# A change to a kernel

A Trainium2 kernel in raw Bass. Each change is traced through the code before it is run; then its result is given, and at the end why.

## The inputs

The reference program's inputs, by name, type and shape:

~~~text
L0_attn_x: float32 [4, 512, 128]
L0_attn_emb_weight: float32 [32, 16]
L0_attn_qkv_w: float32 [3072, 128]
L0_attn_o_w: float32 [128, 1024]
L0_ffn_router_w: float32 [160, 128]
L0_ffn_expert_bias: float32 [160]
L0_ffn_w_gate: float32 [160, 64, 128]
L0_ffn_w_down: float32 [160, 128, 64]
L0_ffn_w_gate_shared: float32 [64, 128]
L0_ffn_w_down_shared: float32 [128, 64]
L0_c: float32 [4, 128]
L0_wmod: float32 [128, 768]
~~~

## The kernel

This version passes the check below. Parts that the changes do not touch are left out, as marked.

~~~python
import math
from contextlib import ExitStack
import numpy as np
import concourse.bass as bass
from concourse import mybir
from concourse.alu_op_type import AluOpType as ALU
F32 = mybir.dt.float32
F32R = mybir.dt.float32r
ACT = mybir.ActivationFunctionType
AX = mybir.AxisListType
P = 128
B, S, D = 4, 512, 128
H, HD = 16, 64
NBUCKET, MAXDIST = 32, 128
E, I, TOPK = 160, 64, 8
ROUTED = 2.5
LN_EPS, SUM_EPS = 1e-5, 1e-9
T = B * S
QT = S // P
NT = T // P
HPAIRS = H // 2
UNITS = 2 * QT
EPAIRS = E // 2
STRIP = 2 * S - P
QKV = 3 * H * HD
HIGH, LOW = 0, 1
PASSES = ((HIGH, HIGH), (HIGH, LOW), (LOW, HIGH))
BANK_PROJ, BANK_S, BANK_T, BANK_O, BANK_Y = 0, 2, 4, 6, 7
BANK_ACC, BANK_G = 0, 4
DEPTH = 4
HALF = T // 2
ROUND = 2 * DEPTH
LAG = 3
def adaln_block(nc, x, emb, qkv_t, o_t, router_t, expert_bias, gate_t_in, down_t, gate_shared_t,
                down_shared_t, c_t, wmod, bucket_onehot, identity, out):
    G = HPAIRS * UNITS
# ... lines 37 to 39 left out
    comb_rows = nc.dram_tensor("comb_rows", [EPAIRS, 2, T], F32, kind="Internal").ap()
    ctx = ExitStack()
    with ctx:
        def sb(name, shape, dt=F32):
            return ctx.enter_context(nc.sbuf_tensor(name, shape, dt))
        def sem(name):
            return ctx.enter_context(nc.semaphore(name))
        ps = ctx.enter_context(nc.psum_tensor("ps", [P, 8, 512], F32))
        ident = sb("ident", [P, P])
# ... lines 49 to 51 left out
        hT = sb("hT", [P, B, 2, S], F32R)
        hcur = sb("hcur", [P, 2, S], F32R)
        strips = sb("strips", [P, H * STRIP])
        PT = sb("PT", [P, 2, 2 * QT * S])
        work = PT[:, :, :].rearrange("p a n -> p (a n)")
        qk = sb("qk", [P, 4, S], F32R)
        qkL = qk[:, 0:2, :]
        qkH = qk[:, 2:4, :]
        stack = sb("stack", [P, 2, 2, 2, S], F32R)
        k_low = sb("k_low", [P, 2, S], F32R)
# ... lines 62 to 67 stand in the diff
        rsum = sb("rsum", [P, UNITS])
        rinv = sb("rinv", [P, UNITS])
        modT = sb("modT", [P, 6, B])
        gate_t = sb("gate_t", [P, 2, B])
        cT = sb("cT", [P, B])
        cS = sb("cS", [P, B])
        stats = sb("stats", [P, NT, 6])
# ... lines 75 to 80 stand in the diff
        ebias = sb("ebias", [P, 2])
        values = v_sb[:, :, :, :].rearrange("p a t n -> p (a t n)")
        onehot = work[0:NBUCKET, 0:2 * S]
        row_sb = work[0:H, 2 * S:4 * S]
        xn = work[:, 2048:4096].rearrange("p (n d) -> p n d", d=D)
        qkv_in = work[:, 4096:4096 + QKV]
        h_full = (prob[:, 0, :], work[:, 4096 + QKV:4096 + QKV + S], work[:, 4096 + QKV + S:8192],
                  prob[:, UNITS - 1, :])
# ... lines 89 to 101 stand in the diff
        w_in = strips[:, 12288:12288 + DEPTH * 2 * P].rearrange("p (r n) -> p r n", r=DEPTH)
        wT_flat = wT[:, :, :].rearrange("p a n -> p (a n)")
        w_parts = wT_flat[:, 0:DEPTH * 4 * P].rearrange("p (r m n) -> p r m n", r=DEPTH, m=2)
        silu = values.rearrange("p (a n) -> p a n", a=2)
        weighted = work[:, 0:4 * HALF].rearrange("p (a n) -> p a n", n=HALF)
# ... lines 107 to 112 stand in the diff
        sil_done, mod_mm = sem("sil_done"), sem("mod_mm")
        row_mm, row_out = sem("row_mm"), sem("row_out")
        grp_mm, grp_high, grp_used = sem("grp_mm"), sem("grp_high"), sem("grp_used")
        var_done, std_done, xn_done, full_done = sem("var_done"), sem("std_done"), sem("xn_done"), sem("full_done")
        dve_step, s_stats = sem("dve_step"), sem("new_stats")
        w_high, w_split = sem("w_high"), sem("w_split")
        s_qk, s_qkh, s_qkl = sem("qk_projected"), sem("qk_high"), sem("qk_low")
        s_stack = [[sem("stack_even0"), sem("stack_even1")], [sem("stack_odd0"), sem("stack_odd1")]]
        s_s, s_ttr, s_exp, s_t = sem("scores"), sem("biased"), sem("exped"), sem("transposed")
        s_ca, s_cd = sem("copied_by_act"), sem("copied_by_dve")
# ... lines 123 to 133 stand in the diff
        s_g, s_silu, s_mul, s_d = sem("gated"), sem("silu_done"), sem("weighted"), sem("down_done")
        s_hh, s_hl = sem("weighted_high"), sem("weighted_low")
        s_z, s_ztr, s_fin, s_out = sem("z_done"), sem("z_transposed"), sem("final"), sem("stored")
        QKV_STEPS = (0, 2, 4, 1, 3, 5)
        FIRST_ORDER = (0, 3, 1, 2)
        FIRST_BANKS = (BANK_S, BANK_O, BANK_Y, BANK_T + 1)
        X2_AHEAD = 1
        def copied(b, g):
            return (s_ca if g % 2 == 0 else s_cd), b * (G // 2) + (g // 2 + 1)
        def copy_unit(copy, n, u):
            head, qt = divmod(u, QT)
# ... lines 145 to 153 stand in the diff
        def _(sp):
            def load_x(batches, name):
                sp.dma_start(x_all[:, batches, :].rearrange("p b (t d) -> p b t d", d=D),
                             x[batches].rearrange("b (t p) d -> p b t d", p=P)).then_inc(ld[name], 16)
            def load_qkv(part):
                sp.dma_start(qkv_in.rearrange("p (n c) -> p n c", n=3)[:, :, part * 512:(part + 1) * 512],
                             qkv_t.rearrange("p (n c) -> p n c", n=3)[:, :, part * 512:(part + 1) * 512]
                             ).then_inc(ld[f"qkv{part}"], 16)
            load_x(slice(0, 1), "x0")
            sp.dma_start(emb_sb, emb).then_inc(ld["emb"], 16)
            sp.dma_start(onehot, bucket_onehot).then_inc(ld["onehot"], 16)
            sp.dma_start(cT[:, :], c_t).then_inc(ld["c"], 16)
            sp.dma_start(wmod_sb, wmod).then_inc(ld["wmod"], 16)
            sp.dma_start(ident[:, :], identity).then_inc(ld["ident"], 16)
# ... lines 168 to 170 left out
            sp.dma_start(bias_rows, row_sb).then_inc(ld["row"], 16)
            sp.wait_ge(ld["row"], 16)
            sp.wait_ge(mod_mm, 1)
            def load_strips(n):
                src = bass.AP(bias_rows.tensor, 2 * n * 2 * S, [[1, P], [2 * S, 2], [1, STRIP]])
                sp.dma_start(strip3[:, 2 * n:2 * n + 2, :], src).then_inc(ld[f"strips{n}"], 16)
# ... lines 177 to 211 left out
            sp.dma_start(ebias[:, 0:1], expert_bias[0:P, :]).then_inc(ld["small"], 16)
            sp.dma_start(ebias[0:E - P, 1:2], expert_bias[P:E, :]).then_inc(ld["small"], 16)
            for b in range(B - 1):
                for n in range(2, HPAIRS + 2):
                    if n == HPAIRS - 2:
                        sp.wait_ge(s_v, b * HPAIRS + HPAIRS)
                        sp.sem_inc(apart, 1)
                        sp.dma_start(hcur[:, :, :].bitcast(F32), hT[:, bass.ds(b + 1, 1), :, :].rearrange(
                            "p o l s -> p (o l) s").bitcast(F32)).then_inc(ld["hcur"], 16)
# ... lines 221 to 225 left out
            def load_weights(i, r):
                at = i * (DEPTH * P) + r * P
                sp.dma_start(w_in[:, r, 0:P], gate_t_in[:, bass.ds(at, P)]).then_inc(s_wi[r], 16)
                sp.dma_start(w_in[:, r, P:2 * P], down_t[bass.ds(at, P), :]).then_inc(s_wi[r], 16)
            def load_rows(i, r, tokens=slice(0, T), loaded=None):
                for half in range(2):
                    row = comb_rows[bass.ds(i * DEPTH + r, 1), half, tokens]
                    sp.dma_start(cb[half * I:(half + 1) * I, r, tokens], row.broadcast_to(
                        [I, tokens.stop - tokens.start])).then_inc(loaded or s_cb[r], 16)
# ... lines 235 to 252 stand in the diff
                    sp.sem_inc(apart, 1)
                    load_weights(i + 1, r)
                    sp.wait_ge(s_mul, i * ROUND + 2 * (r + 1))
                    sp.sem_inc(apart, 1)
                    load_rows(i + 1, r)
            for b in range(B):
                sp.wait_ge(s_fin, b + 1)
                sp.dma_start(out[b].rearrange("(t p) d -> p t d", p=P),
                             x_all[:, b, :].rearrange("p (t d) -> p t d", d=D)).then_inc(s_out, 16)
            sp.wait_ge(s_out, 16 * B)
        @block.tensor
        def _(pe):
            pe.wait_ge(ld["emb"], 16)
            pe.wait_ge(ld["onehot"], 16)
# ... lines 267 to 270 left out
            pe.wait_ge(ld["wmod"], 16)
            for j in range(6):
                last = nc.tensor.matmul(ps[:, BANK_O, j * B:(j + 1) * B], wmod_sb[:, j * D:(j + 1) * D], cS[:, :],
                                        start=True, stop=True)
            last.then_inc(mod_mm, 1)
            pe.wait_ge(ld["ident"], 16)
            def transpose_first(b):
                pe.wait_ge(xn_done, b + 1)
                for t in range(QT):
                    last = nc.tensor.transpose(ps[:, FIRST_BANKS[b], t * P:(t + 1) * P], xn[:, QT * b + t, :],
                                               ident[:, :])
                last.then_inc(grp_mm, 1)
            def project_qk(b, n):
# ... lines 284 to 290 left out
                for part in range(2):
                    for k, (a, m) in enumerate(PASSES):
                        last = nc.tensor.matmul(ps[:, BANK_PROJ + part, :],
# ... lines 294 to 296 left out
            def project_v(b, i):
                half, hp = i % 2, 2 * (i // 2) % HPAIRS
                pe.wait_ge(s_qkl, b * HPAIRS + max(i + 1, 2))
                for t in (2 * half, 2 * half + 1):
                    for k, (a, m) in enumerate(PASSES):
                        last = nc.tensor.matmul(
# ... lines 303 to 318 left out
            def transpose_probs(b, n, u):
# ... lines 320 to 323 left out
                for kb in range(QT):
                    last = nc.tensor.transpose(ps[:, BANK_T + u % 2, kb * P:(kb + 1) * P],
                                               prob[:, u, kb * P:(kb + 1) * P], ident[:, :])
                last.then_inc(s_t, 1)
            def attend(b, n, kb):
                if kb == 0:
                    for unit in (UNITS - 2, UNITS - 1):
                        pe.wait_ge(*copied(b, UNITS * n + unit))
                    pe.wait_ge(s_vc, b * HPAIRS + (2 * (n // 2) + 2))
                    if n >= 1:
                        pe.wait_ge(s_o, b * HPAIRS + n)
                for head in range(2):
                    last = nc.tensor.matmul(
# ... lines 337 to 340 left out
                if kb == QT - 1:
                    last.then_inc(s_pv, 1)
            def project_out(b, n):
                hp = n % HPAIRS
                pe.wait_ge(s_o, b * HPAIRS + (n + 1))
                if hp == 0:
                    pe.wait_ge(s_x2, b + (n // HPAIRS + X2_AHEAD))
                nc.tensor.matmul(ps[:, BANK_Y, :], woT[:, hp, :], oT[:, n % 2, :], start=hp == 0,
                                 stop=hp == HPAIRS - 1, skip_group_check=True).then_inc(s_ymm, 1)
            def transpose_y(b):
                pe.wait_ge(s_yg, b + 1)
# ... lines 352 to 357 stand in the diff
                if n >= 2:
                    attend(b, n - 2, 2)
                    attend(b, n - 2, 3)
# ... lines 361 to 384 left out
                scores(b, n, 6)
                scores(b, n, 7)
                if n == HPAIRS + 1:
# ... lines 388 to 393 stand in the diff
            pe.wait_ge(row_out, 2)
            pe.wait_ge(w_split, 2)
            pe.wait_ge(grp_used, 1)
# ... lines 397 to 402 left out
            pe.wait_ge(ld["ow"], 16)
# ... lines 404 to 408 left out
            attend(B - 1, HPAIRS - 2, 2)
            attend(B - 1, HPAIRS - 2, 3)
# ... lines 411 to 498 stand in the diff
                        last = nc.tensor.matmul(ps[:, bank + c, :], weights(a), rows(m, c), start=start and k == 0,
                                                stop=stop and k == 2, skip_group_check=True)
                return last
            def gate(i, k):
                r, half = divmod(k, 2)
                return product(BANK_G + 2 * half, lambda a: w_parts[:, r, a, 0:P],
                               lambda m, c: hT[:, 2 * half + c, m, :], True, True)
            def down(k, stop):
                k = k % ROUND
                r, half = divmod(k, 2)
                ring = (h_high, h_low)
                return product(BANK_ACC + 2 * half, lambda a: w_parts[:, r, a, P:2 * P],
                               lambda m, c: ring[m][:, k % 4, c * S:(c + 1) * S], False, stop)
            def round_of(i, first):
                for k in range(ROUND):
                    r, half = divmod(k, 2)
                    if half == 0:
# ... lines 516 to 528 stand in the diff
            for k in range(LAG, 0, -1):
                pe.wait_ge(s_hl, rounds * ROUND + 1 - k)
                down(-k, k <= 2).then_inc(s_d, 1)
            for b in range(B):
# ... lines 533 to 535 left out
                for t in range(QT):
                    last = nc.tensor.transpose(ps[:, BANK_G + b % 2, t * P:(t + 1) * P], hw[:, b, t * P:(t + 1) * P],
                                               ident[:, :])
                last.then_inc(s_ztr, 1)
        @block.scalar
        def _(act):
            act.wait_ge(ld["c"], 16)
            nc.scalar.activation(cS[:, :], cT[:, :], ACT.Silu).then_inc(sil_done, 1)
            def deviation(tiles, count):
                act.wait_ge(var_done, count)
                nc.scalar.activation(std[:, tiles], mv[:, tiles, 1], ACT.Sqrt).then_inc(std_done, 1)
            def qkv_high(part):
                act.wait_ge(ld[f"qkv{part}"], 16)
# ... lines 549 to 567 left out
            def exponential(b, n, u):
                act.wait_ge(s_ttr, b * G + (UNITS * n + u + 1))
                nc.scalar.activation(prob[:, u, :], prob[:, u, :], ACT.Exp, bias=nmax[:, u:u + 1],
                                     scale=-1.0, accum_out=rsum[:, u:u + 1]).then_inc(s_exp, 1)
            def copy_probs(b, n, u):
                act.wait_ge(s_t, b * G + (UNITS * n + u + 1))
                if u == 0 and n >= 2:
                    act.wait_ge(s_pv, b * HPAIRS + (n - 1))
                copy_unit(nc.scalar.copy, n, u).then_inc(s_ca, 1)
            def copy_v(b, i):
                act.wait_ge(s_v, b * HPAIRS + (i + 1))
                half = i % 2
# ... lines 580 to 610 left out
            nc.scalar.activation(cS[:, 0:1], cT[:, 0:1], ACT.Exp)
# ... lines 612 to 614 left out
            for b in range(B - 1):
                for n in range(2, HPAIRS + 2):
# ... lines 617 to 664 stand in the diff
            def round_of(i, first, final):
                for k in range(ROUND):
                    r, half = divmod(k, 2)
                    act.wait_ge(s_g, i * ROUND + (k + 1))
                    if not (first and k < 2):
# ... lines 670 to 682 stand in the diff
            round_of(rounds - 1, False, True)
            product_high(rounds, -1)
            for b in range(B):
                act.wait_ge(s_d, rounds * ROUND - (b < 2))
                nc.scalar.activation(hw[:, b, :], ps[:, BANK_ACC + b, :], ACT.Copy,
                                     scale=modT[:, 5, b:b + 1]).then_inc(s_z, 1)
        @block.gpsimd
        def _(pool):
            def normalise(b, n, u):
                if u % 2 == 0:
# ... lines 693 to 702 stand in the diff
            def then(ins):
                steps[0] += 1
                ins.then_inc(dve_step, 1)
                dve.wait_ge(dve_step, steps[0])
            def statistics(b):
                for t in range(QT):
                    last = nc.vector.bn_stats(stats[:, QT * b + t, :], x_all[:, b, t * D:(t + 1) * D])
                then(last)
                for t in range(QT):
                    last = nc.vector.bn_aggr(mv[:, QT * b + t, :], stats[:, QT * b + t, :])
                return last
            def add_eps(tiles):
                nc.vector.tensor_scalar_add(mv[:, tiles, 1], mv[:, tiles, 1], LN_EPS).then_inc(var_done, 1)
            def invert_deviation(tiles, count):
                dve.wait_ge(std_done, count)
                then(nc.vector.reciprocal(rstd[:, tiles], std[:, tiles]))
            def norm(b, dst):
                for n in range(QT * b, QT * (b + 1)):
                    last = nc.vector.tensor_scalar(dst[:, n, :], x_all[:, b, (n % QT) * D:(n % QT + 1) * D],
                                                   mv[:, n, 0:1], rstd[:, n:n + 1], ALU.subtract, ALU.mult)
                last.then_inc(xn_done, 1)
# ... lines 724 to 730 left out
            def modulate(n):
                b = FIRST_ORDER[n]
                dve.wait_ge(grp_mm, b + 1)
                nc.vector.tensor_scalar(h_full[b], ps[:, FIRST_BANKS[b], :], modT[:, 1, b:b + 1], modT[:, 0, b:b + 1],
                                        ALU.mult, ALU.add).then_inc(full_done, 1)
# ... lines 736 to 772 left out
            def add_bias(b, n, u):
# ... lines 774 to 783 left out
                at = strip3[:, 2 * (n % HPAIRS) + head, qt * P:qt * P + S]
# ... lines 785 to 789 left out
            def copy_probs(b, n, u):
                dve.wait_ge(s_t, b * G + (UNITS * n + u + 1))
                if u == 1 and n >= 2:
                    dve.wait_ge(s_pv, b * HPAIRS + (n - 1))
                copy_unit(nc.vector.tensor_copy, n, u).then_inc(s_cd, 1)
            def invert_sums(b, n, u):
                g = UNITS * n + u
                dve.wait_ge(s_exp, b * G + (g + 2))
                if n >= 1:
                    dve.wait_ge(s_prob, b * G + (g - UNITS + 2))
                nc.vector.reciprocal(rinv[:, u:u + 2], rsum[:, u:u + 2]).then_inc(s_rinv, 1)
            def copy_o(b, n):
# ... lines 802 to 804 left out
                nc.vector.tensor_copy(oT[:, n % 2, :], ps[:, BANK_O, :]).then_inc(s_o, 1)
            def gate_y(b):
                dve.wait_ge(s_ymm, b * HPAIRS + HPAIRS)
                nc.vector.tensor_scalar(yT[:, :], ps[:, BANK_Y, :], modT[:, 2, bass.ds(b, 1)], None,
                                        ALU.mult).then_inc(s_yg, 1)
            def new_statistics(b):
                dve.wait_ge(s_x2, b + (1 + X2_AHEAD))
                for t in range(QT):
                    last = nc.vector.bn_stats(
                        stats[:, bass.ds(b * QT + t, 1), :].rearrange("p o k -> p (o k)"),
                        x_all[:, bass.ds(b, 1), t * D:(t + 1) * D].rearrange("p o d -> p (o d)"))
                last.then_inc(s_stats, 1)
            def update_x(b):
# ... lines 818 to 823 stand in the diff
                if n == 0:
                    first_low(1)
# ... lines 826 to 836 left out
                if n == 0:
                    modulate(2)
                    modulate(3)
# ... lines 840 to 845 stand in the diff
                    gate_y(b)
                if n == 0:
                    qkv_low(3)
                    qkv_low(4)
# ... lines 850 to 855 stand in the diff
                    first_low(2)
                    first_low(3)
                copy_probs(b, n, 3)
# ... lines 859 to 864 stand in the diff
            invert_deviation(slice(QT, NT), 2)
            for b in range(1, B):
                norm(b, xn)
            modulate(1)
# ... lines 869 to 873 left out
                    pair(b, n)
            for n in range(2, HPAIRS):
# ... lines 876 to 894 stand in the diff
                banks = PROBS[b]
                probs = [ps[:, banks + t // 2, (t % 2) * E:(t % 2 + 1) * E] for t in range(QT)]
                dve.wait_ge(s_back, b + 1)
                for t in range(QT):
                    last = nc.vector.max(top8[:, first + t, :], probs[t])
                then(last)
                sums, scales = tsum[:, 0, tiles], tsum[:, 1, tiles]
                def replace(t):
                    return nc.vector.match_replace(comb[:, first + t, :], top8[:, first + t, :], probs[t], 0.0)
                nc.vector.tensor_reduce(sums, top8[:, tiles, :], AX.X, ALU.add).then_inc(dve_step, 1)
                replace(0)
                dve.wait_ge(dve_step, steps[0] + 1)
                nc.vector.tensor_scalar_add(sums, sums, SUM_EPS).then_inc(dve_step, 1)
                replace(1)
                dve.wait_ge(dve_step, steps[0] + 2)
                nc.vector.reciprocal(scales, sums).then_inc(dve_step, 1)
                replace(2)
                dve.wait_ge(dve_step, steps[0] + 3)
                nc.vector.tensor_scalar(scales, scales, ROUTED, None, ALU.mult).then_inc(dve_step, 1)
                steps[0] += 4
                then(replace(3))
                nc.vector.tensor_tensor(comb[:, tiles, :].rearrange("p (k n) e -> p k (n e)", k=2),
# ... lines 917 to 931 stand in the diff
                                        ALU.subtract).then_inc(s_w, 1)
            def product_low(i, k):
                dve.wait_ge(s_hh, i * ROUND + (k + 1))
                nc.vector.tensor_tensor(h_low[:, k % 4, :], weighted[:, k % 4, :], h_high[:, k % 4, :].bitcast(F32),
                                        ALU.subtract).then_inc(s_hl, 1)
# ... lines 937 to 945 stand in the diff
                        dve.wait_ge(s_hl, i * ROUND + (k - 3))
                    nc.vector.tensor_tensor(weighted[:, k % 4, :], silu[:, k % 2, :],
                                            cb[:, r, half * HALF:(half + 1) * HALF], ALU.mult).then_inc(s_mul, 1)
                    if not (first and k == 0):
                        product_low(i, k - 1)
                    if half == 1 and not (final and r >= DEPTH - 2):
                        weights_low(i + (r + 2) // DEPTH, (r + 2) % DEPTH)
# ... lines 953 to 959 stand in the diff
            round_of(rounds - 1, False, True)
            product_low(rounds, -1)
            for b in range(B):
                dve.wait_ge(s_ztr, b + 1)
                nc.vector.tensor_tensor(x_all[:, b, :], x_all[:, b, :], ps[:, BANK_G + b % 2, :],
                                        ALU.add).then_inc(s_fin, 1)
def bucket_table():
    half = NBUCKET // 2
# ... lines 968 to 979 left out
_LAYOUT = {
# ... lines 981 to 987 left out
    "L0_ffn_w_down": lambda w: w.transpose(0, 2, 1).reshape(E * I, D),
# ... lines 989 to 991 left out
    "L0_wmod": None,
}
# ... lines 994 to 1000 stand in the diff
    given += [("bucket_onehot", bucket_table()), ("identity", np.eye(P, dtype=np.float32))]
    for name, a in given:
        arrays[f"in_{name}"] = a
        args.append(nc.dram_tensor(f"in_{name}", a.shape, mybir.dt.from_np(a.dtype), kind="ExternalInput").ap())
    out = nc.dram_tensor("out_block", (B, S, D), F32, kind="ExternalOutput").ap()
# ... lines 1006 to 1008 left out
~~~

## The check

Each version is built for the chip and then run in the instruction-level simulator with its race detector on. The run must end, and the outputs must be finite and agree with the reference within bounds. A version can fail by a data race, a semaphore race, a deadlock, NaN or inf, wrong values, a read of memory that it has not written, or a refusal by the build. The simulator fills memory that was never written with NaN and refuses most reads of bytes that still belong to an earlier tile.

## Change 1, to the kernel above

~~~diff
--- before.py
+++ after.py
@@ -62,6 +62,7 @@
         kLow = (k_low[:, :, :], hT[:, 0, :, :])
         v_sb = sb("v_sb", [P, 2, QT, 4 * HD])
         prob = sb("prob", [P, UNITS, S])
+        xn2 = sb("xn2", [P, NT, D])
         oT = sb("oT", [P, 2, S])
         yT = sb("yT", [P, S])
         nmax = sb("nmax", [P, UNITS])
@@ -75,6 +76,7 @@
         mv = sb("mv", [P, NT, 2])
         std = sb("std", [P, NT])
         rstd = sb("rstd", [P, NT])
+        minus_half = sb("minus_half", [P, QT])
         routerT = sb("routerT", [P, E])
         wgsT = sb("wgsT", [P, I])
         wdsT = sb("wdsT", [I, D])
@@ -89,13 +91,12 @@
         wmod_sb = strips[:, 0:6 * D]
         emb_sb = strips[0:NBUCKET, 6 * D:6 * D + H]
         strip3 = strips[:, :].rearrange("p (h n) -> p h n", h=H)
-        h2 = work[:, 0:2048].rearrange("p (c s) -> p c s", c=B)
-        xn2 = work[:, 2048:4096].rearrange("p (n d) -> p n d", d=D)
+        h2 = xn2[:, :, :].rearrange("p (b t) d -> p b (t d)", b=B)
         top8 = work[:, 6656:6784].rearrange("p (n k) -> p n k", k=TOPK)
         tsum = sb("tsum", [P, 2, NT])
-        comb = strips[:, 0:NT * E].rearrange("p (n e) -> p n e", e=E)
-        probsT = strips[:, NT * E:NT * E + T]
-        probsT2 = strips[0:E - P, NT * E + T:NT * E + 2 * T]
+        comb = work[:, 4096:4096 + NT * E].rearrange("p (n e) -> p n e", e=E)
+        probsT = prob[:, UNITS - B:UNITS, :]
+        probsT2 = prob[0:E - P, 0:B, :]
         cb = strips[:, 0:DEPTH * T].rearrange("p (r t) -> p r t", r=DEPTH)
         combT = strips[:, 8192:8192 + T]
         combT2 = strips[0:E - P, 10240:10240 + T]
@@ -107,6 +108,7 @@
         h_high = stack[:, :, :, :, :].rearrange("p a b c s -> p (a b c s)").rearrange("p (a n) -> p a n", n=HALF)
         h_low = wT_flat[:, 2 * HALF:6 * HALF].rearrange("p (a n) -> p a n", n=HALF)
         hw = prob[:, 0:B, :]
+        shared_hidden = (oT[0:I, 0, :], oT[0:I, 1, :], strips[0:I, 13312:13312 + S], strips[0:I, 13312 + S:13312 + 2 * S])
         ld = {n: sem("ld_" + n) for n in ("ident", "c", "wmod", "emb", "onehot", "x0", "x", "qkv0", "qkv1", "ow",
                                           "small", "row", "hcur") + tuple(
             f"strips{n}" for n in range(HPAIRS))}
@@ -123,11 +125,14 @@
         s_v, s_vc, s_pv = sem("v_projected"), sem("v_copied"), sem("pv_done")
         s_rinv, s_prob, s_o = sem("sums_inverted"), sem("normalised"), sem("o_copied")
         s_ymm, s_yg, s_ytr, s_x2 = sem("y_added"), sem("y_gated"), sem("y_transposed"), sem("x_updated")
-        s_comb_late, s_first_rows = sem("combine_late"), sem("first_rows_loaded")
+        s_comb_late = sem("combine_late")
+        s_first_rows = [sem(f"first_rows_loaded{r}") for r in range(DEPTH)]
+        s_aggr, s_var2, s_rstd2, s_half = sem("moments"), sem("variance_eps"), sem("rstd2"), sem("minus_half_set")
         s_back, s_kept = sem("probs_transposed"), sem("top_kept")
-        s_lg, s_sig, s_comb, s_ctr, s_cev, s_cst = (sem("logits"), sem("sigmoid"), sem("combine"),
-                                                    sem("comb_transposed"), sem("comb_copied"), sem("comb_stored"))
-        s_sg, s_ss, s_sd = sem("shared_gate"), sem("shared_silu"), sem("shared_down")
+        s_lg, s_sig, s_comb, s_ctr, s_cev = (sem("logits"), sem("sigmoid"), sem("combine"),
+                                                    sem("comb_transposed"), sem("comb_copied"))
+        s_cst = [sem(f"comb_stored{b}") for b in range(B)]
+        s_sg, s_ss = sem("shared_gate"), sem("shared_silu")
         s_wi = [sem(f"weights_loaded{r}") for r in range(DEPTH)]
         s_cb = [sem(f"rows_loaded{r}") for r in range(DEPTH)]
         s_wh, s_w = sem("weights_high"), sem("weights_split")
@@ -145,9 +150,12 @@
             dst = PT[:, n % 2, head * QT * S:(head + 1) * QT * S].rearrange("p (k s) -> p k s", s=S)
             return copy(dst[:, :, qt * P:(qt + 1) * P],
                         ps[:, BANK_T + u % 2, :].rearrange("p (k s) -> p k s", s=P))
-        LOGITS = (BANK_PROJ, BANK_S, BANK_PROJ, BANK_S)
-        PROBS = (BANK_O, BANK_T, BANK_O, BANK_T)
-        COMBS = (BANK_S, BANK_S, BANK_O, BANK_T)
+        NORMED = (BANK_PROJ, BANK_PROJ + 1, BANK_PROJ, BANK_PROJ + 1)
+        LOGITS = BANK_S
+        PROBS = (BANK_T, BANK_O, BANK_T, BANK_O)
+        COMBS = BANK_PROJ
+        SHARED_ORDER = (2, 3, 0, 1)
+        SHARED = (BANK_G, BANK_G + 1, BANK_ACC + 2, BANK_ACC + 3)
         apart = sem("apart")
         block = ctx.enter_context(nc.Block())
         @block.sync
@@ -235,18 +243,14 @@
             sp.wait_ge(s_ttr, B * G)
             for r in range(DEPTH):
                 load_weights(0, r)
-            flat = comb_rows.rearrange("n two t -> (n two) t")
-            for b in range(B):
-                sp.wait_ge(s_cev, 2 * (b + 1))
-                sp.dma_start(flat[0:P, b * S:(b + 1) * S], combT[:, b * S:(b + 1) * S]).then_inc(s_cst, 16)
-                sp.dma_start(flat[P:E, b * S:(b + 1) * S], combT2[:, b * S:(b + 1) * S]).then_inc(s_cst, 16)
-                if b == 1:
-                    sp.wait_ge(s_cst, 64)
-                    load_rows(0, 0, slice(0, HALF), s_first_rows)
-            sp.wait_ge(s_cst, 32 * B)
-            load_rows(0, 0, slice(HALF, T))
-            for r in range(1, DEPTH):
-                load_rows(0, r)
+            sp.wait_ge(s_cst[0], 32)
+            sp.wait_ge(s_cst[1], 32)
+            for r in range(DEPTH):
+                load_rows(0, r, slice(0, HALF), s_first_rows[r])
+            sp.wait_ge(s_cst[2], 32)
+            sp.wait_ge(s_cst[3], 32)
+            for r in range(DEPTH):
+                load_rows(0, r, slice(HALF, T))
             with sp.Fori(0, EPAIRS // DEPTH - 1) as i:
                 for r in range(DEPTH):
                     sp.wait_ge(s_w, i * DEPTH + (r + 1))
@@ -352,6 +356,24 @@
                 for t in range(QT):
                     last = nc.tensor.transpose(ps[:, BANK_Y, t * P:(t + 1) * P], yT[:, t * P:(t + 1) * P], ident[:, :])
                 last.then_inc(s_ytr, 1)
+            def transpose_normed(b):
+                pe.wait_ge(xn_done, B + b + 1)
+                if b >= 2:
+                    pe.wait_ge(full_done, B + b - 1)
+                else:
+                    pe.wait_ge(s_vc, B * HPAIRS)
+                for t in range(QT):
+                    last = nc.tensor.transpose(ps[:, NORMED[b], t * P:(t + 1) * P], xn2[:, QT * b + t, :], ident[:, :])
+                last.then_inc(grp_mm, 1)
+            def logits(b):
+                pe.wait_ge(full_done, B + b + 1)
+                pe.wait_ge(s_ttr, B * G)
+                if b >= 1:
+                    pe.wait_ge(s_sig, 2 * b)
+                nc.tensor.matmul(ps[:, LOGITS, :], routerT[:, 0:P], h2[:, b, :], start=True,
+                                 stop=True).then_inc(s_lg, 1)
+                nc.tensor.matmul(ps[0:E - P, LOGITS + 1, :], routerT[:, P:E], h2[:, b, :], start=True,
+                                 stop=True).then_inc(s_lg, 1)
             def pair(b, n, final=False):
                 scores(b, n, 0)
                 scores(b, n, 1)
@@ -388,6 +410,9 @@
                     transpose_y(b)
                 if not (final and n >= HPAIRS - 2):
                     project_qk(b, n + 2)
+                if final and n == HPAIRS - 1:
+                    transpose_normed(0)
+                    transpose_normed(1)
                 transpose_probs(b, n, 2)
                 transpose_probs(b, n, 3)
             transpose_first(0)
@@ -411,88 +436,75 @@
             transpose_probs(B - 1, HPAIRS - 1, 4)
             transpose_probs(B - 1, HPAIRS - 1, 5)
             project_out(B - 1, HPAIRS - 2)
+            pe.wait_ge(ld["small"], 80)
+            logits(0)
             transpose_probs(B - 1, HPAIRS - 1, 6)
             transpose_probs(B - 1, HPAIRS - 1, 7)
+            transpose_normed(2)
             for kb in range(QT):
                 attend(B - 1, HPAIRS - 1, kb)
+            logits(1)
             project_out(B - 1, HPAIRS - 1)
-            transpose_y(B - 1)
-            def transpose_normed(b):
-                pe.wait_ge(xn_done, B + b + 1)
-                for t in range(QT):
-                    last = nc.tensor.transpose(ps[:, BANK_S + b, t * P:(t + 1) * P], xn2[:, QT * b + t, :], ident[:, :])
-                last.then_inc(grp_mm, 1)
-            def logits(b):
-                pe.wait_ge(full_done, B + max(b, 1) + 1)
-                if b >= 2:
-                    pe.wait_ge(s_sig, 2 * (b - 1))
-                nc.tensor.matmul(ps[:, LOGITS[b], :], routerT[:, 0:P], h2[:, b, :], start=True,
-                                 stop=True).then_inc(s_lg, 1)
-                nc.tensor.matmul(ps[0:E - P, LOGITS[b] + 1, :], routerT[:, P:E], h2[:, b, :], start=True,
-                                 stop=True).then_inc(s_lg, 1)
             def transpose_sigmoids(b):
                 pe.wait_ge(s_sig, 2 * (b + 1))
-                if b >= 2:
+                if b == 0:
+                    for unit in (UNITS - 2, UNITS - 1):
+                        pe.wait_ge(*copied(B - 1, G - UNITS + unit))
+                elif b == 1:
+                    pe.wait_ge(s_x2, B + X2_AHEAD)
+                else:
                     pe.wait_ge(s_kept, b - 1)
-                if b == 1:
-                    pe.wait_ge(full_done, 2 * B)
                 for t in range(QT):
                     at = ps[:, PROBS[b] + t // 2, (t % 2) * E:(t % 2 + 1) * E]
-                    n = b * S + t * P
-                    nc.tensor.transpose(at[:, 0:P], probsT[:, n:n + P], ident[:, :])
-                    last = nc.tensor.transpose(at[:, P:E], probsT2[:, n:n + P], ident[0:E - P, 0:E - P])
+                    nc.tensor.transpose(at[:, 0:P], probsT[:, b, t * P:(t + 1) * P], ident[:, :])
+                    last = nc.tensor.transpose(at[:, P:E], probsT2[:, b, t * P:(t + 1) * P], ident[0:E - P, 0:E - P])
                 last.then_inc(s_back, 1)
             def transpose_comb(b):
-                if b < 2:
+                if b < B - 1:
                     pe.wait_ge(s_comb, b + 1)
                 else:
-                    pe.wait_ge(s_comb_late, b - 1)
+                    pe.wait_ge(s_comb_late, 1)
                 if b == 0:
-                    pe.wait_ge(s_ss, B)
-                if b == 1:
-                    pe.wait_ge(s_cev, 2)
-                bank = COMBS[b]
+                    pe.wait_ge(full_done, 2 * B)
+                else:
+                    pe.wait_ge(s_cev, 2 * b)
+                bank = COMBS
                 for t in range(QT):
                     nc.tensor.transpose(ps[:, bank, t * P:(t + 1) * P], comb[:, QT * b + t, 0:P], ident[:, :])
                 for t in range(QT):
                     last = nc.tensor.transpose(ps[0:E - P, bank + 1, t * P:(t + 1) * P], comb[:, QT * b + t, P:E],
                                                ident[:, :])
                 last.then_inc(s_ctr, 1)
-            pe.wait_ge(s_ttr, B * G)
-            pe.wait_ge(ld["small"], 80)
-            transpose_normed(0)
-            transpose_normed(1)
-            logits(0)
-            transpose_normed(2)
+            def shared_gate(n):
+                b = SHARED_ORDER[n]
+                if n == 0:
+                    pe.wait_ge(s_sig, 2 * B)
+                if n == 2:
+                    pe.wait_ge(s_kept, 3)
+                nc.tensor.matmul(ps[0:I, SHARED[b], :], wgsT[:, :], h2[:, b, :], start=True,
+                                 stop=True).then_inc(s_sg, 1)
+            def shared_down(n):
+                b = SHARED_ORDER[n]
+                pe.wait_ge(s_ss, n + 1)
+                nc.tensor.matmul(ps[:, BANK_ACC + b, :], wdsT[:, :], shared_hidden[b], start=True, stop=False,
+                                 skip_group_check=True)
+            transpose_sigmoids(0)
+            transpose_y(B - 1)
+            logits(2)
             transpose_normed(3)
-            transpose_sigmoids(0)
-            logits(1)
-            logits(2)
             transpose_sigmoids(1)
             logits(3)
             transpose_sigmoids(2)
-            def shared_gate(b):
-                pe.wait_ge(s_sig, 2 * (2 + (b >= 2) + 1))
-                nc.tensor.matmul(ps[0:I, BANK_ACC + b, :], wgsT[:, :], h2[:, b, :], start=True,
-                                 stop=True).then_inc(s_sg, 1)
+            transpose_comb(0)
             shared_gate(0)
             shared_gate(1)
             transpose_sigmoids(3)
+            transpose_comb(1)
+            shared_down(0)
+            shared_down(1)
+            transpose_comb(2)
             shared_gate(2)
             shared_gate(3)
-            def shared_down(b):
-                pe.wait_ge(s_ss, b + 1)
-                return nc.tensor.matmul(ps[:, BANK_ACC + b, :], wdsT[:, :], hw[0:I, b, :], start=True, stop=False,
-                                        skip_group_check=True)
-            shared_down(0)
-            shared_down(1)
-            transpose_comb(0)
-            transpose_comb(1)
-            transpose_comb(2)
-            transpose_comb(3)
-            pe.wait_ge(s_cev, 4)
-            shared_down(2)
-            shared_down(3).then_inc(s_sd, 1)
             def product(bank, weights, rows, start, stop):
                 for k, (a, m) in enumerate(PASSES):
                     for c in range(2):
@@ -516,13 +528,20 @@
                         pe.wait_ge(s_w, i * DEPTH + (r + 1))
                     if not (first and k < 2):
                         pe.wait_ge(s_silu, i * ROUND + (k - 1))
+                    if first and k == 0:
+                        pe.wait_ge(grp_used, B + 2)
+                        pe.wait_ge(s_ss, B)
+                    if first and k == 1:
+                        transpose_comb(3)
+                        pe.wait_ge(s_cev, 2 * B)
+                        shared_down(2)
+                        shared_down(3)
+                        pe.wait_ge(grp_used, 2 * B)
                     gate(i, k).then_inc(s_g, 1)
                     if not (first and k < LAG):
                         pe.wait_ge(s_hl, i * ROUND + (k + 1 - LAG))
                         down(k - LAG, False).then_inc(s_d, 1)
             rounds = EPAIRS // DEPTH
-            pe.wait_ge(s_cev, 2 * B)
-            pe.wait_ge(grp_used, 2 * B)
             round_of(0, True)
             with pe.Fori(1, rounds) as i:
                 round_of(i, False)
@@ -617,48 +636,57 @@
                     pair(b, n)
             for n in range(2, HPAIRS):
                 pair(B - 1, n, True)
-            copy_probs(B - 1, HPAIRS - 1, 4)
-            copy_probs(B - 1, HPAIRS - 1, 6)
-            deviation(slice(0, NT), 3)
-            nc.scalar.activation(cS[:, 0:1], cT[:, 0:1], ACT.Sigmoid)
             def modulate(b):
                 act.wait_ge(grp_mm, B + b + 1)
-                nc.scalar.activation(h2[:, b, :], ps[:, BANK_S + b, :], ACT.Identity, bias=modT[:, 3, b:b + 1],
+                nc.scalar.activation(h2[:, b, :], ps[:, NORMED[b], :], ACT.Identity, bias=modT[:, 3, b:b + 1],
                                      scale=modT[:, 4, b:b + 1]).then_inc(full_done, 1)
             def sigmoids(b):
+                act.wait_ge(s_t, B * G - B + b + 1)
                 for part, (rows, to) in enumerate(((slice(0, P), probsT), (slice(0, E - P), probsT2))):
                     act.wait_ge(s_lg, 2 * b + part + 1)
-                    nc.scalar.activation(to[:, b * S:(b + 1) * S], ps[rows, LOGITS[b] + part, :], ACT.Sigmoid,
+                    nc.scalar.activation(to[:, b, :], ps[rows, LOGITS + part, :], ACT.Sigmoid,
                                          bias=ebias[rows, part:part + 1]).then_inc(s_sig, 1)
-            modulate(0)
-            modulate(1)
-            sigmoids(0)
-            modulate(2)
-            modulate(3)
-            for b in range(1, B):
-                sigmoids(b)
-                nc.scalar.copy(hT[:, b - 1, HIGH, :], h2[:, b - 1, :]).then_inc(grp_high, 1)
-            nc.scalar.copy(hT[:, B - 1, HIGH, :], h2[:, B - 1, :]).then_inc(grp_high, 1)
-            def scale_comb(b):
-                act.wait_ge(s_kept, b + 1)
-                for t in range(QT * b, QT * (b + 1)):
-                    last = nc.scalar.activation(comb[:, t, :], comb[:, t, :], ACT.Copy, scale=tsum[:, 1, t:t + 1])
-                last.then_inc(s_comb, 1)
+            def second_high(b):
+                nc.scalar.copy(hT[:, b, HIGH, :], h2[:, b, :]).then_inc(grp_high, 1)
             def copy_comb(b):
                 act.wait_ge(s_ctr, b + 1)
-                bank = COMBS[b]
-                nc.scalar.copy(combT[:, b * S:(b + 1) * S], ps[:, bank, :]).then_inc(s_cev, 1)
-                nc.scalar.copy(combT2[:, b * S:(b + 1) * S], ps[0:E - P, bank + 1, :]).then_inc(s_cev, 1)
-            for b in range(B):
-                act.wait_ge(s_sg, b + 1)
-                nc.scalar.activation(hw[0:I, b, :], ps[0:I, BANK_ACC + b, :], ACT.Silu).then_inc(s_ss, 1)
-            scale_comb(0)
-            scale_comb(1)
-            for b in range(B):
-                copy_comb(b)
+                nc.scalar.copy(combT[:, b * S:(b + 1) * S], ps[:, COMBS, :]).then_inc(s_cev, 1)
+                nc.scalar.copy(combT2[:, b * S:(b + 1) * S], ps[0:E - P, COMBS + 1, :]).then_inc(s_cev, 1)
+            flat = comb_rows.rearrange("n two t -> (n two) t")
+            def store_comb(b):
+                act.wait_ge(s_cev, 2 * (b + 1))
+                act.dma_start(flat[0:P, b * S:(b + 1) * S], combT[:, b * S:(b + 1) * S]).then_inc(s_cst[b], 16)
+                act.dma_start(flat[P:E, b * S:(b + 1) * S], combT2[:, b * S:(b + 1) * S]).then_inc(s_cst[b], 16)
+            def shared_silu(n):
+                act.wait_ge(s_sg, n + 1)
+                b = SHARED_ORDER[n]
+                nc.scalar.activation(shared_hidden[b], ps[0:I, SHARED[b], :], ACT.Silu).then_inc(s_ss, 1)
             def weights_high(i, r):
                 act.wait_ge(s_wi[r], i * 32 + 32)
                 nc.scalar.copy(w_parts[:, r, HIGH, :], w_in[:, r, :]).then_inc(s_wh, 1)
+            modulate(0)
+            modulate(1)
+            copy_probs(B - 1, HPAIRS - 1, 4)
+            nc.scalar.activation(cS[:, 0:1], cT[:, 0:1], ACT.Sigmoid)
+            copy_probs(B - 1, HPAIRS - 1, 6)
+            modulate(2)
+            sigmoids(0)
+            sigmoids(1)
+            for b in range(3):
+                second_high(b)
+            sigmoids(2)
+            weights_high(0, 0)
+            weights_high(0, 1)
+            modulate(3)
+            sigmoids(3)
+            copy_comb(0)
+            store_comb(0)
+            second_high(3)
+            nc.scalar.activation(cS[:, 0:1], cT[:, 0:1], ACT.Silu)
+            shared_silu(0)
+            shared_silu(1)
+            copy_comb(1)
+            store_comb(1)
             def product_high(i, k):
                 act.wait_ge(s_mul, i * ROUND + (k + 1))
                 nc.scalar.copy(h_high[:, k % 4, :], weighted[:, k % 4, :]).then_inc(s_hh, 1)
@@ -670,13 +698,18 @@
                         act.wait_ge(s_mul, i * ROUND + (k - 1))
                     nc.scalar.activation(silu[:, k % 2, :], ps[:, BANK_G + 2 * half:BANK_G + 2 * half + 2, :].rearrange(
                         "p c s -> p (c s)"), ACT.Silu).then_inc(s_silu, 1)
+                    if first and k == 0:
+                        copy_comb(3)
+                        store_comb(3)
                     if not (first and k == 0):
                         product_high(i, k - 1)
                     if half == 1 and not (final and r >= DEPTH - 2):
                         weights_high(i + (r + 2) // DEPTH, (r + 2) % DEPTH)
             rounds = EPAIRS // DEPTH
-            weights_high(0, 0)
-            weights_high(0, 1)
+            copy_comb(2)
+            store_comb(2)
+            shared_silu(2)
+            shared_silu(3)
             round_of(0, True, False)
             with act.Fori(1, rounds - 1) as i:
                 round_of(i, False, False)
@@ -693,10 +726,26 @@
                     pool.wait_ge(s_rinv, b * (G // 2) + (UNITS * n + u) // 2 + 1)
                 nc.gpsimd.tensor_scalar(prob[:, u, :], prob[:, u, :], rinv[:, u:u + 1], None,
                                         ALU.mult).then_inc(s_prob, 1)
+            def invert_deviation(b):
+                tiles = slice(QT * b, QT * (b + 1))
+                pool.wait_ge(s_var2, b + 1)
+                nc.gpsimd.tensor_tensor(rstd[:, tiles], mv[:, tiles, 1], minus_half[:, :], ALU.pow).then_inc(s_rstd2, 1)
+            def scale_comb(b):
+                pool.wait_ge(s_kept, b + 1)
+                for t in range(QT * b, QT * (b + 1)):
+                    last = nc.gpsimd.tensor_scalar(comb[:, t, :], comb[:, t, :], tsum[:, 1, t:t + 1], None, ALU.mult)
+                last.then_inc(s_comb, 1)
+            nc.gpsimd.memset(minus_half[:, :], -0.5).then_inc(s_half, 1)
+            pool.wait_ge(s_half, 1)
             for b in range(B):
                 for n in range(HPAIRS):
                     for u in range(UNITS):
+                        if b >= 1 and n == 4 and u == 0:
+                            invert_deviation(b - 1)
                         normalise(b, n, u)
+            invert_deviation(B - 1)
+            for b in range(3):
+                scale_comb(b)
         @block.vector
         def _(dve):
             steps = [0]
@@ -818,6 +867,18 @@
                 dve.wait_ge(s_ytr, b + 1)
                 x_b = x_all[:, bass.ds(b, 1), :].rearrange("p o n -> p (o n)")
                 nc.vector.tensor_tensor(x_b, x_b, ps[:, BANK_Y, :], ALU.add).then_inc(s_x2, 1)
+            def moments(b):
+                dve.wait_ge(s_stats, b + 1)
+                for n in range(QT * b, QT * (b + 1)):
+                    last = nc.vector.bn_aggr(mv[:, n, :], stats[:, n, :])
+                last.then_inc(s_aggr, 1)
+            def variance_eps(b):
+                tiles = slice(QT * b, QT * (b + 1))
+                dve.wait_ge(s_aggr, b + 1)
+                nc.vector.tensor_scalar_add(mv[:, tiles, 1], mv[:, tiles, 1], LN_EPS).then_inc(s_var2, 1)
+            def norm2(b):
+                dve.wait_ge(s_rstd2, b + 1)
+                norm(b, xn2)
             def pair(b, n, final=False):
                 add_bias(b, n, 0)
                 add_bias(b, n, 1)
@@ -840,6 +901,8 @@
                 if n >= 1:
                     copy_probs(b, n - 1, 7)
                 invert_sums(b, n, 2)
+                if n == 3 and b >= 1:
+                    moments(b - 1)
                 add_bias(b, n, 4)
                 add_bias(b, n, 5)
                 if n == HPAIRS + 1:
@@ -850,6 +913,8 @@
                     qkv_low(5)
                 copy_probs(b, n, 1)
                 invert_sums(b, n, 4)
+                if n == 3 and b >= 1:
+                    variance_eps(b - 1)
                 add_bias(b, n, 6)
                 add_bias(b, n, 7)
                 if n == 0:
@@ -859,6 +924,9 @@
                 invert_sums(b, n, 6)
                 if not (final and n >= HPAIRS - 2):
                     qk_low(b, n + 2)
+                elif n == HPAIRS - 2:
+                    norm2(0)
+                    norm2(1)
             qk_low(0, 0)
             then(statistics(3))
             add_eps(slice(QT, NT))
@@ -876,19 +944,15 @@
                 pair(B - 1, n, True)
             copy_o(B - 1, HPAIRS - 2)
             copy_probs(B - 1, HPAIRS - 1, 5)
+            norm2(2)
             copy_probs(B - 1, HPAIRS - 1, 7)
             copy_o(B - 1, HPAIRS - 1)
             gate_y(B - 1)
             update_x(B - 1)
             new_statistics(B - 1)
-            dve.wait_ge(s_stats, B)
-            for n in range(NT):
-                last = nc.vector.bn_aggr(mv[:, n, :], stats[:, n, :])
-            then(last)
-            add_eps(slice(0, NT))
-            invert_deviation(slice(0, NT), 3)
-            for b in range(B):
-                norm(b, xn2)
+            moments(B - 1)
+            variance_eps(B - 1)
+            norm2(B - 1)
             def keep_top(b):
                 first = QT * b
                 tiles = slice(first, first + QT)
@@ -917,15 +981,14 @@
                                         ps[:, banks:banks + 2, 0:2 * E],
                                         comb[:, tiles, :].rearrange("p (k n) e -> p k (n e)", k=2),
                                         ALU.subtract).then_inc(s_kept, 1)
-            for b in range(B):
-                keep_top(b)
-            for b in range(2, B):
-                dve.wait_ge(s_kept, b + 1)
-                for t in range(QT * b, QT * (b + 1)):
-                    last = nc.vector.tensor_scalar(comb[:, t, :], comb[:, t, :], tsum[:, 1, t:t + 1], None, ALU.mult)
-                last.then_inc(s_comb_late, 1)
-            for b in range(B):
+            def second_low(b):
                 modulated_low(B + b, hT[:, b, :, :], h2[:, b, :])
+            keep_top(0)
+            keep_top(1)
+            second_low(0)
+            second_low(1)
+            keep_top(2)
+            second_low(2)
             def weights_low(i, r):
                 dve.wait_ge(s_wh, i * DEPTH + (r + 1))
                 nc.vector.tensor_tensor(w_parts[:, r, LOW, :], w_in[:, r, :], w_parts[:, r, HIGH, :].bitcast(F32),
@@ -937,9 +1000,9 @@
             def round_of(i, first, final):
                 for k in range(ROUND):
                     r, half = divmod(k, 2)
-                    if first and k == 0:
-                        dve.wait_ge(s_first_rows, 32)
-                    elif half == 0 or (first and k == 1):
+                    if first and half == 0:
+                        dve.wait_ge(s_first_rows[r], 32)
+                    elif first or half == 0:
                         dve.wait_ge(s_cb[r], i * 32 + 32)
                     dve.wait_ge(s_silu, i * ROUND + (k + 1))
                     if not (first and k < 4):
@@ -953,7 +1016,12 @@
             rounds = EPAIRS // DEPTH
             weights_low(0, 0)
             weights_low(0, 1)
-            dve.wait_ge(s_sd, 1)
+            keep_top(B - 1)
+            dve.wait_ge(s_kept, B)
+            for t in range(NT - QT, NT):
+                last = nc.vector.tensor_scalar(comb[:, t, :], comb[:, t, :], tsum[:, 1, t:t + 1], None, ALU.mult)
+            last.then_inc(s_comb_late, 1)
+            second_low(B - 1)
             round_of(0, True, False)
             with dve.Fori(1, rounds - 1) as i:
                 round_of(i, False, False)
@@ -994,7 +1062,7 @@
 def kernel(**inputs):
     import concourse.bacc as bacc
     from concourse.bass_utils import run_bass_kernel_spmd
-    nc = bacc.Bacc("TRN2", target_bir_lowering=False, num_devices=1)
+    nc = bacc.Bacc("TRN2", target_bir_lowering=False, num_devices=1, dynamic_dma_scratch_size=4096)
     arrays, args = {}, []
     a = {n: np.asarray(inputs[n]) for n in _LAYOUT}
     given = [(n, np.ascontiguousarray(lay_out(a[n]) if lay_out else a[n])) for n, lay_out in _LAYOUT.items()]
~~~

### Trace

1. The diff, in order.
   - Buffers: `xn2` becomes its own [P,16,128] tile, `minus_half` is [P,4], and `h2` now views `xn2`. `comb` moves to work 4096..6656. `probsT` is prob units 4..7, `probsT2` is units 0..3, and `shared_hidden` is two oT slots plus strips 13312..14336.
   - Semaphores: `s_first_rows` and `s_cst` are split, `s_aggr`, `s_var2`, `s_rstd2` and `s_half` are new, and `s_sd` goes.
   - Banks: NORMED 0,1; LOGITS 2,3; PROBS 4/6; COMBS 0,1; SHARED 4,5,2,3.
   - SP: row loads become halves for every r; the stores move to ACT.
   - PE: normed transposes and logits interleave with the last pair; shared gate and down are reordered; transpose_comb(3) goes into round 0.
   - ACT: the tail is reordered. Pool: reciprocal deviation by `ALU.pow`, and scaling of comb 0..2. DVE: moments spread over pairs, `norm2`, reordered `keep_top`. The build passes a DMA scratch of 4096.

2. Space. `xn2` costs 16*128*4 = 8192 bytes and `minus_half` 16, so growth is 8208. The Trainium skill's SBUF page gives a 16 KiB descriptor scratch; 4096 instead would free 12288. The full total cannot be formed, but growth is smaller than the space released. No printed DMA is issued from Pool, and the new ones are `act.dma_start`.

3. Overlaps. w_in ends at 12288+1024 = 13312, where shared_hidden[2] starts; the last ends at 14336 = 16*896. combT and combT2 fill 8192..12288 and cb fills 0..8192. `weighted` is work 0..4096, comb starts at 4096, and top8 starts at 6656 = 4096+2560. All disjoint.

4. Is `h2` written while `xn2` is still needed? modulate(b) waits `grp_mm, B + b + 1`, raised by the last transpose of those four tiles, and writes exactly h2[b], the same tiles. Norm writes of other b touch other tiles. The alias holds.

5. Second LayerNorm. In pair(b,3), b>=1, DVE runs `moments(b - 1)`, which waits `s_stats, b`, and then `variance_eps(b - 1)`, which waits `s_aggr`. Pool at (b,4,0) waits `s_var2, b`. For b=1, 2, 3 this yields s_rstd2 = 1, 2, 3; the last comes after the loops. Could Pool block DVE? Reaching (b,4,0) needs only pair 3 inversions, and `variance_eps` sits before the last of them. norm2(0) and norm2(1) run at the end of final pair 6 with s_rstd2 1 and 2 available. The call placing `new_statistics(b)` inside the pairs is left out; nothing printed contradicts it preceding pair(b+1,3).
   Operands of the pow are [P,4] SBUF fp32; (var+eps)^-0.5 replaces sqrt and reciprocal. The Trainium skill does not say whether Pool takes pow. `minus_half` is guarded by `pool.wait_ge(s_half, 1)`.

6. Banks 0,1 for normed transposes. b=0,1 wait `s_vc, 32`, after every V copy; project_v(3,7) itself waited s_qkl 32. b=2 waits full_done 5 (bank 0 read by modulate(0)), and b=3 waits 6. Batches 0 and 1 need nothing from the ACT tail, so PE does not block pair 7.

7. PE tail against ACT and DVE.
   - logits(0) needs full_done 5, from ACT's first tail instruction. transpose_probs 6 and 7 need copies 4 and 5: ACT copies 4 after modulate(1), and DVE copies 5 after copy_o(6).
   - transpose_normed(2) needs xn_done 7 from norm2(2), then attend(7) needs copies 6 and 7. Both are reachable.
   - logits(1) needs full_done 6 and s_sig 2. ACT reaches sigmoids(0) after modulate(2), whose transpose is already issued.
   - transpose_sigmoids(0) writes banks 4,5 after copies 62 and 63. transpose_sigmoids(1) writes 6,7 after s_x2 5, so update_x(3) and copy_o(7) have finished with them.
   - logits(2) needs s_sig 4. transpose_normed(3) needs Pool's last inversion, which depends on DVE's variance_eps(3) only. logits(3) needs full_done 8 and s_sig 6; ACT runs sigmoids(2), weights_high twice, then modulate(3). No cycle.

8. Sigmoid outputs in `prob`. sigmoids(b) waits s_t >= 252+b+1; b=0 gives 253, which is unit 4 of the last pair transposed. Units 0..3 went earlier. All normalisation of a unit precedes its transpose.

9. Same-engine read after write: second_high(2) reads h2[2] before sigmoids(2), whose s_lg wait would have covered it. Is modulate(2) complete? ACT waits s_lg 3 in sigmoids(1). logits(1) waited s_sig 2, raised by sigmoids(0), issued after modulate(2). The Trainium skill's PSUM page calls ScalarE a strict FIFO and says an engine-attached increment fires on completion. Thus s_sig 2 follows modulate(2), and ACT has waited on its consequence. second_high(0) and (1) are covered by s_lg 2 and 4, and second_high(3) by s_lg 8.

10. Comb. keep_top(0) writes comb in PT slot 1 only after s_back 1, which PE raises after attend(7). Matmuls complete in order, so PT reads are done. Pool scales after s_kept; the DVE version waits `s_kept, B`. transpose_comb(0) waits full_done 8 for banks 0,1, and later ones wait s_cev 2b. transpose_comb(2) needs keep_top(2), behind second_low(0) and (1), which need the high copies ACT issues early. Closed.

11. Shared expert. Gates for b=2,3 use banks 2,3 after s_sig 8; those for b=0,1 use 4,5 after s_kept 3, which ends keep_top(2). Down for b=2,3 waits s_ss 1 and 2. Down for b=0,1 writes banks 0,1 after s_cev 8. oT slots are overwritten after project_out(7) by way of s_sg. The strips part is free after s_ttr 256.

12. Round 0. gate(0,0) waits s_w 1, grp_used 6 and s_ss 4; banks 4,5 have been read. ACT takes s_g 1, does silu, then copy_comb(3). PE at k=1 waits s_comb_late 1; DVE issues keep_top(3), scaling and second_low(3) before round_of, so it does not need s_g. PE then waits s_cev 8 and grp_used 8. Bank 6,7 reads ended before s_comb_late. down(0) comes at k=3, after shared_down(2) and (3) set the bits with start=True.

13. Rows. Each first half adds 2*16 = 32 to s_first_rows[r], and each second half 32 to s_cb[r]. DVE waits the first for half 0 and s_cb 32 for half 1; round i then expects i*32+32. Both stores of a batch share s_cst[b], and SP waits the full 32. store_comb waits s_cev. ACT issues store 3 before product_high(0,0), so DVE at k=1 gets its rows.

14. Removed `s_sd`: it kept `weighted` from overwriting h2 in work 0..2048. h2 is no longer there, so no reader is left unguarded.

15. No fault stands. The riskiest new access is second_high(2) reading h2[2], closed by `pe.wait_ge(s_sig, 2 * b)` in logits(1) and ACT's s_lg wait. Residual doubt lies in Pool's pow and the unseen call of new_statistics. The forecast is a pass.

Verdict before the run: it passes the check (chance of passing: 82 in 100).

### Result

The version passed the check. It also gave the right result on a Trainium2 chip.

## Why change 1 passed

A near version failed with a semaphore race:

~~~text
SemaphoreRace: SP (I-542) waits for semaphore $174 comb_stored >= 64, which can be met by Activation (I-5510) (incremented it to 16), Activation (I-5511) (incremented it to 32), Activation (I-5522) (incremented it to 48), Activation (I-5523) (incremented it to 64) and also by Activation (I-5511) (incremented it to 32), Activation (I-5522) (incremented it to 48), Activation (I-5523) (incremented it to 64), Activation (I-5532) (incremented it to 80): on hardware the wait may pass after either.
~~~

From that version to this one (the hunks that bear on the fault; 5 others are left out):

~~~diff
--- before.py
+++ after.py
@@ -126,9 +126,11 @@
         s_rinv, s_prob, s_o = sem("sums_inverted"), sem("normalised"), sem("o_copied")
         s_ymm, s_yg, s_ytr, s_x2 = sem("y_added"), sem("y_gated"), sem("y_transposed"), sem("x_updated")
+        s_comb_late = sem("combine_late")
         s_first_rows = [sem(f"first_rows_loaded{r}") for r in range(DEPTH)]
         s_aggr, s_var2, s_rstd2, s_half = sem("moments"), sem("variance_eps"), sem("rstd2"), sem("minus_half_set")
         s_back, s_kept = sem("probs_transposed"), sem("top_kept")
-        s_lg, s_sig, s_comb, s_ctr, s_cev, s_cst = (sem("logits"), sem("sigmoid"), sem("combine"),
-                                                    sem("comb_transposed"), sem("comb_copied"), sem("comb_stored"))
+        s_lg, s_sig, s_comb, s_ctr, s_cev = (sem("logits"), sem("sigmoid"), sem("combine"),
+                                                    sem("comb_transposed"), sem("comb_copied"))
+        s_cst = [sem(f"comb_stored{b}") for b in range(B)]
         s_sg, s_ss = sem("shared_gate"), sem("shared_silu")
         s_wi = [sem(f"weights_loaded{r}") for r in range(DEPTH)]
@@ -242,8 +244,10 @@
             for r in range(DEPTH):
                 load_weights(0, r)
-            sp.wait_ge(s_cst, 64)
+            sp.wait_ge(s_cst[0], 32)
+            sp.wait_ge(s_cst[1], 32)
             for r in range(DEPTH):
                 load_rows(0, r, slice(0, HALF), s_first_rows[r])
-            sp.wait_ge(s_cst, 32 * B)
+            sp.wait_ge(s_cst[2], 32)
+            sp.wait_ge(s_cst[3], 32)
             for r in range(DEPTH):
                 load_rows(0, r, slice(HALF, T))
@@ -649,10 +656,13 @@
             def store_comb(b):
                 act.wait_ge(s_cev, 2 * (b + 1))
-                act.dma_start(flat[0:P, b * S:(b + 1) * S], combT[:, b * S:(b + 1) * S]).then_inc(s_cst, 16)
-                act.dma_start(flat[P:E, b * S:(b + 1) * S], combT2[:, b * S:(b + 1) * S]).then_inc(s_cst, 16)
+                act.dma_start(flat[0:P, b * S:(b + 1) * S], combT[:, b * S:(b + 1) * S]).then_inc(s_cst[b], 16)
+                act.dma_start(flat[P:E, b * S:(b + 1) * S], combT2[:, b * S:(b + 1) * S]).then_inc(s_cst[b], 16)
             def shared_silu(n):
                 act.wait_ge(s_sg, n + 1)
                 b = SHARED_ORDER[n]
                 nc.scalar.activation(shared_hidden[b], ps[0:I, SHARED[b], :], ACT.Silu).then_inc(s_ss, 1)
+            def weights_high(i, r):
+                act.wait_ge(s_wi[r], i * 32 + 32)
+                nc.scalar.copy(w_parts[:, r, HIGH, :], w_in[:, r, :]).then_inc(s_wh, 1)
             modulate(0)
             modulate(1)
~~~

The likeliest break was counting the combine-row stores. `store_comb` now runs on Activation, while SP waits before its row loads. The line `act.dma_start(flat[0:P, ...` ends in `.then_inc(s_cst[b], 16)`, and its partner does the same. Each semaphore therefore receives exactly two 16s, and `sp.wait_ge(s_cst[0], 32)` and `sp.wait_ge(s_cst[1], 32)` can be met only by that batch's two stores.

The near version used one `s_cst` and `sp.wait_ge(s_cst, 64)`. Its message says 64 can come from I-5510, I-5511, I-5522 and I-5523, or from the last three plus I-5532. I-5532 is likely the first store of batch 2, since nothing made Activation hold it until SP had passed or until the four earlier stores had completed. SP could then load rows while a store from batch 0 was unfinished.

In the kernel before the change, SP issued the stores itself and executed `sp.wait_ge(s_cst, 64)` before batch 2's, so no later increment could be pending.

The rule comes from the message. The Trainium skill's DMA page supports it: completion is not FIFO per issuing engine, and DMAs in flight that share a semaphore can fill each other's count.

The trace in hindsight. The forecast was right. Step 13 decided it: "Both stores of a batch share s_cst[b], and SP waits the full 32." Recounted, 2 x 16 = 32 and no other printed line raises that semaphore. It did not say why a shared count would fail, and step 15 ranked the `h2[2]` read as riskiest instead; that chain through `s_sig` 2 and `s_lg` 3 recounts correctly.



Steps 5, 7 and 8 rested partly on left-out lines: the call of `new_statistics`, the waits in `transpose_probs`, and normalisation before transposition. The passes in the simulator and on the chip settle that the build accepts Pool's `ALU.pow`, that its values suffice, that the tiles fit, and that no cycle arises there.

To carry over. When DMA stores move to another engine's queue than the one that waits for them, check whether later stores can be in flight both before a cumulative wait passes and before the stores it counts have completed; if so, give each awaited group its own semaphore and wait for its full count.
